# Half-wise softmax inversion and output projection, with the routing steps placed differently in the vector engine's attention loop

A Trainium2 kernel in raw Bass, reviewed for correctness before it was run.

## The reference

~~~python
import numpy as np
import jax
import jax.numpy as jnp
def _softmax(x, axis=-1):
    return jax.nn.softmax(x, axis=axis)
def _gelu(x):
    return jax.nn.gelu(x, approximate=True)
def _silu(x):
    return jax.nn.silu(x)
def _sigmoid(x):
    return jax.nn.sigmoid(x)
def _layernorm(x, axis=-1, eps=1e-05):
    m = jnp.mean(x, axis=axis, keepdims=True)
    v = jnp.var(x, axis=axis, keepdims=True)
    return (x - m) / jnp.sqrt(v + eps)
def _scatter_add(tgt, idx, src, axis=0):
    return tgt.at[idx].add(src)
def _segment_sum(src, seg, n):
    return jax.ops.segment_sum(src, seg, n)
kernel_name = 'mk_flamingo_gated_d1_seqx_r8_32e749'
def setup_inputs(seed: int=0):
    np.random.seed(seed)
    _w = jnp.asarray
    def _rec_inputs():
        import jax
        import jax.numpy as jnp
        _rk = jax.random.key(seed)
        x = 7.22e-05 + 1 * jax.random.normal(jax.random.fold_in(_rk, 1), (16, 256, 128), jnp.float32)
        _lenS = 256 - jax.random.randint(jax.random.fold_in(_rk, 7), (16,), 0, max(1, 256 // 4) + 1, jnp.int32)
        _lenS2 = 64 - jax.random.randint(jax.random.fold_in(_rk, 8), (16,), 0, max(1, 64 // 4) + 1, jnp.int32)
        _ctx_1024P = jax.random.normal(jax.random.fold_in(_rk, 11), (16, 16, 128), jnp.float32)
        _ctx_1024c = jax.random.dirichlet(jax.random.fold_in(_rk, 511), 0.3 * jnp.ones((16,), jnp.float32), (16, 64))
        _ctx_1024t = jnp.einsum('bsk,bkd->bsd', _ctx_1024c, _ctx_1024P)
        _ctx_1024t = _ctx_1024t * jax.lax.rsqrt(jnp.mean(jnp.square(_ctx_1024t)) + 1e-12) * 0.953939
        ctx_1024 = 4.13588e-05 + 0.999923 * (_ctx_1024t + 0.3 * jax.random.normal(jax.random.fold_in(_rk, 611), (16, 64, 128), jnp.float32))
        _validS = jnp.arange(256)[None, :] < _lenS[:, None]
        _validS2 = jnp.arange(64)[None, :] < _lenS2[:, None]
        _causal = jnp.tril(jnp.ones((256, 256), dtype=bool))
        mask_1x1xSxS2_ik0 = jnp.where(jnp.broadcast_to(_validS2[0:1, None, None, :], (1, 1, 256, 64)), 0, 1).astype(jnp.int32)
        _g = jax.random.normal(jax.random.fold_in(_rk, 9001), (2, 1), jnp.float32)
        _g = jnp.sign(_g) * jnp.maximum(jnp.abs(_g), 1.0) + (_g == 0) * 1.0
        g_xattn = _g[0]
        g_ffn = _g[1]
        return (x, ctx_1024, mask_1x1xSxS2_ik0, g_xattn, g_ffn)
    x, ctx_1024, mask_1x1xSxS2_ik0, g_xattn, g_ffn = _rec_inputs()
    def _L0_xattn_setup():
        import jax, jax.numpy as jnp
        import numpy as np
        import math
        D_MODEL = 128
        N_HEADS = 16
        D_K = D_MODEL // N_HEADS
        B, S = (4, 256)
        key = jax.random.key(seed)
        ks = jax.random.split(key, 11)
        sc = 1.0 / math.sqrt(D_MODEL)
        inp = {'q': jax.random.normal(ks[0], (B, S, D_MODEL), jnp.float32), 'k': jax.random.normal(ks[1], (B, S, D_MODEL), jnp.float32), 'v': jax.random.normal(ks[2], (B, S, D_MODEL), jnp.float32), 'mask': jnp.tril(jnp.ones((S, S), jnp.int32))[None, None], 'wq': jax.random.normal(ks[3], (D_MODEL, D_MODEL), jnp.float32) * sc, 'bq': jnp.zeros((D_MODEL,), jnp.float32), 'wk': jax.random.normal(ks[4], (D_MODEL, D_MODEL), jnp.float32) * sc, 'bk': jnp.zeros((D_MODEL,), jnp.float32), 'wv': jax.random.normal(ks[5], (D_MODEL, D_MODEL), jnp.float32) * sc, 'bv': jnp.zeros((D_MODEL,), jnp.float32), 'wo': jax.random.normal(ks[6], (D_MODEL, D_MODEL), jnp.float32) * sc, 'bo': jnp.zeros((D_MODEL,), jnp.float32)}
        return inp
    _L0_xattn_all = _L0_xattn_setup()
    _L0_xattn_in = {k: v for k, v in _L0_xattn_all.items() if k in ('wq', 'bq', 'wk', 'bk', 'wv', 'bv', 'wo', 'bo')}
    del _L0_xattn_all
    def _L0_ffn_setup():
        import jax, jax.numpy as jnp
        import numpy as np
        DIM = 128
        HIDDEN = 512
        E = 8
        B, S = (2, 512)
        key = jax.random.key(seed)
        ks = jax.random.split(key, 8)
        sd = 1.0 / np.sqrt(DIM)
        sh = 1.0 / np.sqrt(HIDDEN)
        return {'x': jax.random.normal(ks[0], (B, S, DIM), dtype=jnp.float32), 'router_w': jax.random.uniform(ks[1], (DIM, E), jnp.float32, -sd, sd), 'router_b': jax.random.uniform(ks[2], (E,), jnp.float32, -sd, sd), 'w1': jax.random.uniform(ks[3], (E, DIM, 2 * HIDDEN), jnp.float32, -sd, sd), 'b1': jax.random.uniform(ks[4], (E, 2 * HIDDEN), jnp.float32, -sd, sd), 'w2': jax.random.uniform(ks[5], (E, HIDDEN, DIM), jnp.float32, -sh, sh), 'b2': jax.random.uniform(ks[6], (E, DIM), jnp.float32, -sh, sh)}
    _L0_ffn_all = _L0_ffn_setup()
    _L0_ffn_in = {k: v for k, v in _L0_ffn_all.items() if k in ('router_w', 'router_b', 'w1', 'b1', 'w2', 'b2')}
    del _L0_ffn_all
    return {'x': x, 'ctx_1024': ctx_1024, 'mask_1x1xSxS2_ik0': mask_1x1xSxS2_ik0, 'g_xattn': g_xattn, 'g_ffn': g_ffn, 'L0_xattn_wq': _L0_xattn_in['wq'], 'L0_xattn_bq': _L0_xattn_in['bq'], 'L0_xattn_wk': _L0_xattn_in['wk'], 'L0_xattn_bk': _L0_xattn_in['bk'], 'L0_xattn_wv': _L0_xattn_in['wv'], 'L0_xattn_bv': _L0_xattn_in['bv'], 'L0_xattn_wo': _L0_xattn_in['wo'], 'L0_xattn_bo': _L0_xattn_in['bo'], 'L0_ffn_router_w': _L0_ffn_in['router_w'], 'L0_ffn_router_b': _L0_ffn_in['router_b'], 'L0_ffn_w1': _L0_ffn_in['w1'], 'L0_ffn_b1': _L0_ffn_in['b1'], 'L0_ffn_w2': _L0_ffn_in['w2'], 'L0_ffn_b2': _L0_ffn_in['b2']}
def reference(x, ctx_1024, mask_1x1xSxS2_ik0, g_xattn, g_ffn, L0_xattn_wq, L0_xattn_bq, L0_xattn_wk, L0_xattn_bk, L0_xattn_wv, L0_xattn_bv, L0_xattn_wo, L0_xattn_bo, L0_ffn_router_w, L0_ffn_router_b, L0_ffn_w1, L0_ffn_b1, L0_ffn_w2, L0_ffn_b2):
    import jax
    import jax.numpy as jnp
    def _L0_xattn_ref(q, k, v, mask, wq, bq, wk, bk, wv, bv, wo, bo):
        import jax, jax.numpy as jnp
        import numpy as np
        import math
        D_MODEL = 128
        N_HEADS = 16
        D_K = D_MODEL // N_HEADS
        B, S = (4, 256)
        b = q.shape[0]
        def split_heads(x):
            return x.reshape(b, -1, N_HEADS, D_K).transpose(0, 2, 1, 3)
        qh = split_heads(q @ wq + bq)
        kh = split_heads(k @ wk + bk)
        vh = split_heads(v @ wv + bv)
        scores = jnp.einsum('bhqd,bhkd->bhqk', qh, kh) / math.sqrt(D_K)
        scores = jnp.where(mask == 0, jnp.float32(-1000000000.0), scores)
        attn = jax.nn.softmax(scores, axis=-1)
        ctx = jnp.einsum('bhqk,bhkd->bhqd', attn, vh)
        ctx = ctx.transpose(0, 2, 1, 3).reshape(b, -1, D_MODEL)
        return ctx @ wo + bo
    def _L0_ffn_ref(x, router_w, router_b, w1, b1, w2, b2):
        import jax, jax.numpy as jnp
        import numpy as np
        DIM = 128
        HIDDEN = 512
        E = 8
        B, S = (2, 512)
        logits = jnp.einsum('bsd,de->bse', x, router_w) + router_b
        probs = jax.nn.softmax(logits, axis=-1)
        top1 = jnp.argmax(probs, axis=-1)
        out = jnp.zeros_like(x)
        for i in range(E):
            h = jnp.einsum('bsd,df->bsf', x, w1[i]) + b1[i]
            a, g = jnp.split(h, 2, axis=-1)
            y = jnp.einsum('bsh,hd->bsd', a * jax.nn.sigmoid(g), w2[i]) + b2[i]
            out = out + jnp.where((top1 == i)[..., None], y, 0.0)
        return out
    x = x + jnp.tanh(g_xattn[0]) * _L0_xattn_ref(_layernorm(x, axis=-1), ctx_1024, ctx_1024, mask_1x1xSxS2_ik0, L0_xattn_wq, L0_xattn_bq, L0_xattn_wk, L0_xattn_bk, L0_xattn_wv, L0_xattn_bv, L0_xattn_wo, L0_xattn_bo)
    x = x + jnp.tanh(g_ffn[0]) * _L0_ffn_ref(_layernorm(x, axis=-1), L0_ffn_router_w, L0_ffn_router_b, L0_ffn_w1, L0_ffn_b1, L0_ffn_w2, L0_ffn_b2)
    return x
_drawn_inputs = setup_inputs
def setup_inputs(seed=0):
    import zlib
    import numpy as np
    out = dict(_drawn_inputs(seed))
    spreads = {'L0_xattn_bq': (0.0, 0.1),
     'L0_xattn_bk': (0.0, 0.8),
     'L0_xattn_bv': (0.0, 0.1),
     'L0_xattn_bo': (0.0, 0.1)}
    factors = {'L0_ffn_b1': 4.347}
    for name, (base, spread) in spreads.items():
        noise = np.random.default_rng([zlib.crc32(name.encode()), seed]).standard_normal(out[name].shape)
        drawn = base * np.exp(spread * noise) if base else spread * noise
        out[name] = jnp.asarray(drawn.astype(out[name].dtype))
    for name, factor in factors.items():
        out[name] = (out[name] * factor).astype(out[name].dtype)
    return out
~~~

## The kernel before

This version passed the check below.

Parts that the change does not touch are left out, as marked.

~~~python
from contextlib import ExitStack
import concourse.bass as bass
from concourse import mybir
ALU = mybir.AluOpType
ACT = mybir.ActivationFunctionType
AX = mybir.AxisListType
F32 = mybir.dt.float32
F32R = mybir.dt.float32r
BF16 = mybir.dt.bfloat16
I32 = mybir.dt.int32
P = 128
MASKED = -(2.0 ** 100)
def need(eng, sem, value):
    if isinstance(value, int) and value <= 0:
        return
    eng.wait_ge(sem, value)
def gated_xattn_moe(nc, x, ctx_in, mask, g_xattn, g_ffn, wq, bq, wk, bk, wv, bv, wo, bo,
                    router_w, router_b, w1, b1, w2, b2, out):
    B, S, D = x.shape
    C = ctx_in.shape[1]
    H = 16
    DK = D // H
    E = router_w.shape[1]
    F2 = w1.shape[2]
    F = F2 // 2
    FB = F // P
    TB = S // P
    T = B * TB
    N = B * S
    G = 4
    HG = H // G
    SLOT = P // G
    H2 = H // 2
    PAIRS = H // 2
    SCALE = float(DK) ** -0.5
    EPS = 1e-5
    CH = 4
    CT = T // CH
    NF = 4
    FP = NF // 2
    SG = 4
    KB = B // 2
    ROW = 2 * D + 8
    REGION = N + P
    FT = T + E - 1
    SPARE = FT - T
    ROWS = E * REGION + SPARE * P
    NO_TOKEN = 2 * N
    GT = 4 * TB
    GROUPS = [(0, 3), (3, 6), (6, 9), (9, 11), (11, 13), (13, 16)]
    LAST_GROUP = len(GROUPS) - 1
    EARLY = 3
    ET = GROUPS[EARLY][1] * TB
    T1 = (ET * P - E * (P - 1)) // P
    T2 = FT - T1
    routed_by = {}
    for n, (b0, b1_) in enumerate(GROUPS):
        for b in range(b0, b1_):
            routed_by[b] = n
    LATE = B - 4
    logits_at = {b: b + (3 if b < LATE else 2) for b in range(B)}
    choose_at = [logits_at[b_end - 1] for b0, b_end in GROUPS]
    place_at = [n + 1 for n in choose_at]
    choose_at[LAST_GROUP] = place_at[LAST_GROUP] = B + 9
    routed = nc.dram_tensor("routed_rows", (ROWS, ROW), F32, kind="Internal").ap()
    pad_block = routed[E * REGION:E * REGION + P, :].rearrange("(a b) r -> a (b r)", a=16)
    out_rows = out.rearrange("b s d -> (b s) d")
    with ExitStack() as stack:
        def sb(name, shape, dt=F32):
            return stack.enter_context(nc.sbuf_tensor("sb_" + name, shape, dt))
        def sem(name):
            return stack.enter_context(nc.semaphore(name))
# ... lines 73 to 131 left out
        pT = sb("pT", [P, G, 2, S])
        inv = sb("inv", [P, S])
        oT = sb("oT", [P, S])
        hold = sb("hold", [1, 1])
        st2 = sb("st2", [P, TB, 6])
# ... lines 137 to 156 left out
        NR = T1
# ... lines 158 to 182 left out
        def bank(name, n=1):
            return stack.enter_context(nc.psum_tensor("ps_" + name, [P, n * 512], F32))
        psA = bank("A", 2)
        psB = [bank(f"B{g}") for g in range(G)]
        psO = bank("O")
        psY = bank("Y")
        shift_parts = shift[:, :, :].rearrange("p t (g x) -> p t g x", g=G)
# ... lines 190 to 209 left out
        a_psum, a_max, shift_hi, shift_ready, shift_psum, sm_ready = (
            sem(n) for n in ("a_psum", "a_max", "shift_hi", "shift_ready", "shift_psum", "sm_ready"))
        b_psum, p_ready, pv_done, inv_ready, o_ready = (
            sem(n) for n in ("b_psum", "p_ready", "pv_done", "inv_ready", "o_ready"))
        wo_psum, xb_ready, x2_ready, st2_done, mv2_ready, rstd2_ready, h_ready = (
            sem(n) for n in ("wo_psum", "xb_ready", "x2_ready", "st2_done", "mv2_ready", "rstd2_ready", "h_ready"))
        sigmoid_set = sem("sigmoid_set")
        t2_psum, t2_evac, lg_psum, lg_ready = (sem(n) for n in ("t2_psum", "t2_evac", "lg_psum", "lg_ready"))
# ... lines 218 to 228 left out
        W_IN = 8 * 16
        W_PARTS = 4
        W_BIG = (2 * W_PARTS + 1) * 16
        IDENT = 2
        CONSTANTS = 14
        FIRST = -1
# ... lines 235 to 300 left out
        def _(pool):
# ... lines 302 to 323 left out
            def rstd(c):
                t0, t1 = c * SG, (c + 1) * SG
                pool.wait_ge(stats_done, 2 * t1)
                need(pool, rstd_ready, 2 * c)
                pool.tensor_scalar(neg1[:, 0:SG], mv1[:, t0:t1, 0], -1.0, None, ALU.mult).then_inc(rstd_step, 1)
                pool.tensor_scalar(ve1[:, 0:SG], mv1[:, t0:t1, 1], EPS, None, ALU.add).then_inc(rstd_step, 1)
                pool.wait_ge(rstd_step, 2 * c + 2)
                pool.tensor_tensor(rstd1[:, t0:t1], ve1[:, 0:SG], minus_half[:, 0:SG], ALU.pow).then_inc(rstd_ready, 1)
                pool.wait_ge(rstd_ready, 2 * c + 1)
                pool.tensor_tensor(nmr1[:, t0:t1], neg1[:, 0:SG], rstd1[:, t0:t1], ALU.mult).then_inc(rstd_ready, 1)
            def add_bias(b):
                pool.wait_ge(bo_ready, 1)
# ... lines 336 to 349 left out
            def rstd_2(b):
# ... lines 351 to 353 left out
                need(pool, rstd2_ready, 2 * b)
                pool.tensor_scalar(neg2[:, :], mv2[:, par, :, 0], -1.0, None, ALU.mult).then_inc(rstd2_step, 1)
                pool.tensor_scalar(ve2[:, :], mv2[:, par, :, 1], EPS, None, ALU.add).then_inc(rstd2_step, 1)
                pool.wait_ge(rstd2_step, 2 * b + 2)
                pool.tensor_tensor(rstd2[:, par, :], ve2[:, :], minus_half[:, 0:TB], ALU.pow).then_inc(rstd2_ready, 1)
                pool.wait_ge(rstd2_ready, 2 * b + 1)
                pool.tensor_tensor(nmr2[:, par, :], neg2[:, :], rstd2[:, par, :], ALU.mult).then_inc(rstd2_ready, 1)
            for c in range(4):
                rstd(c)
# ... lines 363 to 365 left out
            for i in range(0, B):
# ... lines 367 to 372 left out
                if 0 < i < B - 1:
                    rstd_2(i - 1)
                for n, (b0, b_end) in enumerate(GROUPS):
                    if place_at[n] == i and n <= EARLY:
                        ready = b_end * TB
                if i == B - 1:
                    pool.wait_ge(p_ready, G * (B - 1) + 1)
# ... lines 380 to 389 left out
                if i == 5:
                    pool.wait_ge(w_big, W_BIG)
                    pool.wait_ge(tanh_done, 1)
                    pool.tensor_scalar(b2_g[:, :, :].rearrange("p e d -> p (e d)"),
                                       b2_g[:, :, :].rearrange("p e d -> p (e d)"), tanh_g[:, 1:2], None, ALU.mult)\
                        .then_inc(b2_ready, 1)
            while sent < ready:
# ... lines 397 to 441 left out
        def _(act):
# ... lines 443 to 468 left out
            def turn_out(j):
                act.wait_ge(t_psum, j + 1)
                act.activation(turned[:, j % 2, :], (psO, psY)[j % 2][:, :], ACT.Copy).then_inc(t_evac, 1)
            def rows_out(b):
                act.wait_ge(t_psum, turned_by(b))
                act.wait_ge(q_psum, turned_by(b) - 2)
                act.activation(turned[:, b % 2, 0:S], psB[1][:, S:2 * S], ACT.Copy).then_inc(t_evac, 1)
            def queries(j):
                act.wait_ge(q_psum, j + 1)
                act.activation(qT[:, 2 * j:2 * j + 2, :].rearrange("p b s -> p (b s)"),
                               (psA, psO)[j % 2][:, 0:512], ACT.Identity, bias=b_q[:, 0:1]).then_inc(q_ready, 1)
            def queries_out(b):
                act.wait_ge(q_psum, turned_by(b))
# ... lines 482 to 618 left out
        def _(dve):
# ... lines 620 to 648 left out
            dve.tensor_copy(ctxT[:, 0:8, :, :],
                            psO[:, :].rearrange("p (b c) -> p b c", b=8)[:, :, None, :].to_broadcast([P, 8, 2, C])).then_inc(ctx_evac, 1)
            dve.wait_ge(mask_sem, 16)
            dve.tensor_scalar(mask_b[:, :, :, :], mask_i[:, :, None, :].to_broadcast([P, TB, 2, C]), 0.0, MASKED,
                              ALU.is_equal, ALU.mult).then_inc(mask_dve, 1)
            def statistics(c):
                t0, t1 = c * SG, (c + 1) * SG
# ... lines 656 to 665 left out
            def normalize(j):
                dve.wait_ge(rstd_ready, 2 * j + 1)
                for k in range(0, 4, 2):
                    t = 4 * j + k
                    dve.tensor_scalar(xh[:, j % 2, k, :], xr[:, t, 0:D], mv1[:, t, 0:1], rstd1[:, t:t + 1],
                                      ALU.subtract, ALU.mult).then_inc(xh_dve, 1)
            def keys4(c, h):
                dve.wait_ge(k_evac, c + 1)
                dve.tensor_scalar(k4[:, KB * c:KB * c + KB, h, :], kT[:, KB * c:KB * c + KB, :], head4[:, h:h + 1], None,
                                  ALU.mult).then_inc(k4_ready, 1)
            def keys8(c, h):
                dve.wait_ge(k_evac, c + 1)
                dve.tensor_scalar(k8[:, KB * c:KB * c + KB, h, :], kT[:, KB * c:KB * c + KB, :], head8[:, h:h + 1], None,
                                  ALU.mult).then_inc(k8_dve, 1)
            statistics(0)
            dve.wait_ge(wv_sem, 16)
            for k in range(2):
                dve.tensor_copy(w_vp[:, :].rearrange("p (g k r) -> p g k r", k=2, r=16)[:, :, k, :],
                                w_v[:, :].rearrange("p (g k r) -> p g k r", k=2, r=16)[:, :, 1 - k, :])\
                    .then_inc(wv_swapped, 1)
            statistics(1)
            dve.wait_ge(mask_psum, 1)
            dve.tensor_copy(maskT[:, :], psM16[:, 0:S]).then_inc(mask_evac, 1)
            for h in range(HG, H2):
                keys8(0, h)
            normalize(0)
            statistics(2)
            keys4(0, 0)
            keys4(0, 1)
            normalize(1)
            keys4(0, 2)
            keys4(0, 3)
            dve.tensor_copy(tile_0[:, :, :], tile_i[:, :, :]).then_inc(const_dve, 1)
            queries(0)
            keys4(1, 0)
            def biases():
                dve.wait_ge(w_in, W_IN)
                dve.tensor_copy(b_vb[:, :], b_v[:, 0:1].to_broadcast([P, P])).then_inc(bv_ready, 1)
            def output_bias():
                dve.wait_ge(bo_psum, 1)
                dve.tensor_tensor(bo_g[:, :], psO[:, P:2 * P], b_o[:, :], ALU.add).then_inc(bo_sum, 1)
                dve.tensor_copy(b1T[:, :, :].rearrange("p e k -> p (e k)"), psO[:, 0:E * F2 // P])\
                    .then_inc(b1_ready, 1)
                dve.wait_ge(bo_sum, 1)
                dve.wait_ge(tanh_done, 1)
                dve.tensor_scalar(bo_g[:, :], bo_g[:, :], tanh_g[:, 0:1], None, ALU.mult).then_inc(bo_ready, 1)
            dve.wait_ge(const_dve, 12)
            def invert(b):
                dve.wait_ge(pv_done, b + 1)
                need(dve, o_ready, b)
                dve.reciprocal(inv[:, :], psO[:, S:2 * S]).then_inc(inv_ready, 1)
                dve.wait_ge(inv_ready, b + 1)
                need(dve, wo_psum, b)
                dve.tensor_tensor(oT[:, :], psO[:, 0:S], inv[:, :], ALU.mult).then_inc(o_ready, 1)
            def maximum(b, t):
                dve.wait_ge(a_psum, TB * b + t + 1)
                dve.tensor_reduce(top[:, b % 2, t, :], psA[:, :].rearrange("p (h k) -> p h k", k=C), AX.X,
                                  ALU.max).then_inc(a_max, 1)
            def add_residual(b):
                dve.wait_ge(wo_psum, b + 1)
                dve.wait_ge(xb_ready, b + 1)
                dve.scalar_tensor_tensor(out=xr[:, TB * b:TB * (b + 1), 0:D],
                                         in0=psY[:, 0:S].rearrange("p (t d) -> p t d", d=D),
                                         scalar=tanh_g[:, 0:1], in1=xr[:, TB * b:TB * (b + 1), 0:D],
                                         op0=ALU.mult, op1=ALU.add).then_inc(x2_ready, 1)
            def statistics2(b):
                dve.wait_ge(x2_ready, b + 1)
                for k in range(TB):
                    dve.bn_stats(st2[:, k, :], xr[:, TB * b + k, 0:D]).then_inc(st2_done, 1)
            def moments2(b):
                dve.wait_ge(st2_done, TB * (b + 1))
                need(dve, rstd2_ready, 2 * (b - 1))
                for k in range(TB):
                    dve.bn_aggr(mv2[:, b % 2, k, :], st2[:, k, :]).then_inc(mv2_ready, 1)
            def shift_high(b):
                dve.wait_ge(a_max, TB * (b + 1))
                need(dve, shift_psum, b)
                if b == 0:
                    dve.wait_ge(shift_zero, 1)
                dve.tensor_scalar(shift_parts[:, :, :, 0:HG], tops[:, b % 2, :, :, :], -1.0, None, ALU.mult)\
                    .then_inc(shift_hi, 1)
            def shift_low(b):
                dve.wait_ge(shift_hi, b + 1)
                dve.scalar_tensor_tensor(out=shift_parts[:, :, :, HG:2 * HG], in0=tops[:, b % 2, :, :, :], scalar=-1.0,
                                         in1=shift_parts[:, :, :, 0:HG], op0=ALU.mult, op1=ALU.subtract)\
                    .then_inc(shift_ready, 1)
            def choose(n):
                b0, b_end = GROUPS[n]
                t0, t1 = b0 * TB, b_end * TB
                nt = t1 - t0
                r = 7 * n
                dve.wait_ge(lg_ready, b_end)
                dve.tensor_tensor(lg[:, 0:nt, :], lg_raw[:, t0:t1, :], b_r[:, None, :].to_broadcast([P, nt, E]), ALU.add)\
                    .then_inc(route_dve, 1)
# ... lines 760 to 764 left out
                dve.wait_ge(route_dve, r + 3)
                dve.tensor_tensor(lrev[:, 0:nt, :], leq[:, 0:nt, :], rev_expert[:, None, :].to_broadcast([P, nt, E]),
                                  ALU.mult).then_inc(route_dve, 1)
                dve.wait_ge(route_dve, r + 4)
                dve.tensor_reduce(lbest[:, 0:nt], lrev[:, 0:nt, :], AX.X, ALU.max).then_inc(route_dve, 1)
                dve.wait_ge(route_dve, r + 5)
                dve.tensor_tensor(onehot[:, t0:t1, :], lrev[:, 0:nt, :], lbest[:, 0:nt, None].to_broadcast([P, nt, E]),
                                  ALU.is_equal).then_inc(onehot_ready, 1)
            def place(n):
                b0, b_end = GROUPS[n]
                t0, t1 = b0 * TB, b_end * TB
                nt = t1 - t0
                r = 7 * n
                dve.wait_ge(rank_psum, n + 1)
                need(dve, region_ready, n)
                dve.tensor_tensor(slot[:, 0:nt, :], rank_bank(n)[:, 0:nt * E].rearrange("p (t e) -> p t e", e=E),
                                  region0[:, None, :].to_broadcast([P, nt, E]), ALU.add).then_inc(route_dve, 1)
                dve.wait_ge(route_dve, r + 6)
                dve.tensor_tensor(region0[:, :], rank_bank(n)[:, nt * E:(nt + 1) * E], region0[:, :], ALU.add)\
                    .then_inc(region_ready, 1)
                dve.tensor_tensor(slot1[:, 0:nt, :], slot[:, 0:nt, :], onehot[:, t0:t1, :], ALU.mult).then_inc(route_dve, 1)
                dve.wait_ge(route_dve, r + 7)
                with nc.allow_low_precision(reason="row numbers: integers below 2**24"):
                    dve.tensor_reduce(pos[:, t0:t1], slot1[:, 0:nt, :], AX.X, ALU.add).then_inc(pos_ready, 1)
            for i in range(FIRST, B - 1):
                if has(i - 1):
                    invert(i - 1)
                if has(i + 1):
                    maximum(i + 1, 0)
                if i == FIRST:
                    queries(1)
                    biases()
                if i == 0:
                    output_bias()
                    statistics(3)
                if has(i - 1):
                    add_residual(i - 1)
                    statistics2(i - 1)
                    moments2(i - 1)
                for n, (b0, b_end) in enumerate(GROUPS):
                    if place_at[n] == i:
                        place(n)
                if has(i + 1):
                    maximum(i + 1, 1)
                if has(i + 1):
                    shift_high(i + 1)
                    shift_low(i + 1)
                if i == FIRST:
                    for h in range(1, HG):
                        keys4(1, h)
                    for h in range(HG, H2):
                        keys8(1, h)
                if 0 <= i < 4:
                    statistics(4 + i)
                for n, (b0, b_end) in enumerate(GROUPS):
                    if choose_at[n] == i:
                        choose(n)
            chain = [0]
            def link(ins):
                chain[0] += 1
                ins.then_inc(table_dve, 1)
                dve.wait_ge(table_dve, chain[0])
            def first_table():
                link(dve.tensor_tensor(count_i, region0[0:1, :], region_first[0:1, :], ALU.subtract))
                link(dve.tensor_scalar(count_i, count_i, -P, None, ALU.bitwise_and))
                link(dve.tensor_copy(full, count_i))
                link(dve.tensor_tensor_scan(cum, full, zero_e[:, :], 0.0, ALU.add, ALU.add))
                link(dve.tensor_scalar(jump, full, -1.0, float(REGION), ALU.mult, ALU.add))
                link(dve.tensor_tensor(past[:, 0:T1, :], tile_0[:, 0:T1, :], cum[:, None, :].to_broadcast([1, T1, E]), ALU.is_ge))
                link(dve.tensor_tensor(jumps[:, 0:T1, :], past[:, 0:T1, :], jump[:, None, :].to_broadcast([1, T1, E]), ALU.mult))
                with nc.allow_low_precision(reason="expert numbers: integers below 8"):
                    dve.tensor_reduce(tile_expert[:, 0:T1], past[:, 0:T1, :], AX.X, ALU.add).then_inc(table1_ready, 1)
                link(dve.tensor_reduce(r_sum[:, 0:T1], jumps[:, 0:T1, :], AX.X, ALU.add))
                dve.tensor_tensor(tile_row[:, 0:T1], tile_0[:, 0:T1, 0], r_sum[:, 0:T1], ALU.add).then_inc(table1_ready, 1)
            def tiles_taken():
                link(dve.tensor_tensor(part, full, cum, ALU.subtract))
                link(dve.tensor_scalar(part, part, float(T1 * P), 0.0, ALU.add, ALU.max))
                dve.memset(taken[:, E:E + 1], 0.0).then_inc(table_dve, 1)
                chain[0] += 1
                link(dve.tensor_tensor(taken[:, 0:E], part, full, ALU.min))
                link(dve.tensor_tensor(step_e, taken[:, 1:E + 1], taken[:, 0:E], ALU.subtract))
                link(dve.tensor_scalar(step_e, step_e, float(REGION), None, ALU.add))
            def tiles_left():
                link(dve.scalar_tensor_tensor(out=count_i, in0=region0[0:1, :], scalar=float(P - 1), in1=region_first[0:1, :],
                                              op0=ALU.add, op1=ALU.subtract))
                link(dve.tensor_scalar(count_i, count_i, -P, None, ALU.bitwise_and))
                link(dve.tensor_tensor(full, count_i, taken[:, 0:E], ALU.subtract))
                link(dve.tensor_tensor_scan(cum2, full, zero_e[:, :], 0.0, ALU.add, ALU.add))
                link(dve.tensor_tensor(jump2, step_e, full, ALU.subtract))
            def second_table():
                link(dve.tensor_tensor(past[:, :, :], tile_0[:, :, :], cum2[:, None, :].to_broadcast([1, T2, E]), ALU.is_ge))
                link(dve.tensor_tensor(jumps[:, :, :], past[:, :, :], jump2[:, None, :].to_broadcast([1, T2, E]), ALU.mult))
                link(dve.tensor_reduce(e_sum, past[:, :, :], AX.X, ALU.add))
            def second_rows():
                link(dve.tensor_reduce(r_sum, jumps[:, :, :], AX.X, ALU.add))
                dve.tensor_scalar(tile_expert[:, T1:FT], e_sum, float(E - 1), None, ALU.min).then_inc(table_ready, 1)
                dve.scalar_tensor_tensor(out=tile_row[:, T1:FT], in0=r_sum, scalar=taken[:, 0:1], in1=tile_0[:, :, 0],
# ... lines 862 to 870 left out
            def gate(t):
# ... lines 872 to 875 left out
                for f in range(FB):
                    dve.wait_ge(sig_ready, FB * t + f + 1)
                    dve.scalar_tensor_tensor(
                        out=hid[:, k, f * P:(f + 1) * P], in0=up_bank(k)[:, f * P:(f + 1) * P],
                        scalar=b1T[:, bass.ds(e, 1), f:f + 1].rearrange("p o f -> p (o f)"),
                        in1=sig[:, k, f * P:(f + 1) * P], op0=ALU.add, op1=ALU.mult).then_inc(hid_ready, 1)
            def finish(t):
                k = t % NR
                dve.wait_ge(y_psum, t + 1)
                dve.wait_ge(res_ready, t + 1)
                need(dve, stored[k], 16 * (t // NR))
                dve.scalar_tensor_tensor(out=fo[:, k, :], in0=(psO, psY)[t % 2][:, 0:D], scalar=tanh_g[:, 1:2],
                                         in1=fr[:, k, 0:D], op0=ALU.mult, op1=ALU.add).then_inc(fo_ready[k], 1)
            invert(B - 2)
            first_table()
# ... lines 891 to 896 left out
            moments2(B - 2)
            place(LAST_GROUP - 1)
            invert(B - 1)
            gate(0)
            coming = expert(2)
            for t in range(FT):
# ... lines 903 to 915 left out
                if t == 4:
                    choose(LAST_GROUP)
                if t == 5:
                    place(LAST_GROUP)
                    dve.wait_ge(region_ready, LAST_GROUP + 1)
                    dve.tensor_copy(pad_i[:, :], region0[0:1, :]).then_inc(pad_ready, 1)
# ... lines 922 to 929 left out
        def _(pe):
            pe.wait_ge(const_pool, IDENT)
            pe.wait_ge(ctx_sem, 16)
            for c in range(2):
                for k in range(4):
                    last = pe.transpose((psO, psY)[c][:, k * P:(k + 1) * P], ctx_sb[:, 4 * c + k, :], ident[:, :])
                last.then_inc(ctx_psum, 1)
            def project_keys(c):
# ... lines 938 to 949 left out
            def turn_in(j):
                pe.wait_ge(xh_dve, 2 * (j + 1))
                pe.wait_ge(xh_act, 2 * (j + 1))
                for k in range(4):
                    last = pe.transpose((psO, psY)[j % 2][:, k * P:(k + 1) * P], xh[:, j % 2, k, :], ident[:, :])
                last.then_inc(t_psum, 1)
            def project(j):
                pe.wait_ge(t_evac, j + 1)
                pe.wait_ge(k_evac, 1)
                pe.matmul((psA, psO)[j % 2][:, 0:512], w_q[:, :], turned[:, j % 2, :], start=True, stop=True)\
                    .then_inc(q_psum, 1)
            def project_values(c):
# ... lines 962 to 969 left out
            def biases():
                pe.wait_ge(w_in, W_IN)
                pe.wait_ge(bv_ready, 1)
                pe.wait_ge(q_ready, FP)
                pe.transpose(psO[:, 0:E * F2 // P], b1_in_rows[:, :], ident[0:E * F2 // P, 0:E * F2 // P])
                pe.matmul(psO[:, P:2 * P], b_vb[:, :], w_o[:, :], start=True, stop=True).then_inc(bo_psum, 1)
            def turn_rows(b):
                pe.wait_ge(xh_act, 2 * turned_by(b))
# ... lines 978 to 985 left out
            def maxima(b, t):
# ... lines 987 to 993 left out
                for hf in range(2):
                    r = slice(C * hf, C * hf + C)
                    pe.matmul(psA[:, hf * 512:(hf + 1) * 512], qm[r, b, t * P:(t + 1) * P],
                              k8[r, b, :, :].rearrange("p h k -> p (h k)"), start=True, stop=False,
                              tile_position=(C * hf, 0))
                for hf in range(2):
                    r = slice(C * hf, C * hf + C)
                    last = pe.matmul(psA[:, hf * 512:(hf + 1) * 512], maskT[r, t * P:(t + 1) * P],
                                     identb[r, None, C * hf:C * hf + C].to_broadcast([C, H2, C]), start=False, stop=True,
                                     tile_position=(C * hf, 0))
                last.then_inc(a_psum, 1)
            def scores(b):
                need(pe, p_ready, G * b)
                need(pe, lg_ready, sum(at < b for at in logits_at.values()))
                need(pe, t2_evac, b - 2)
                need(pe, region_ready, sum(at < b for at in place_at))
                if b == 0:
                    pe.wait_ge(v_ready, 8)
                if streamed(b + 2):
                    pe.wait_ge(q_ready, turned_by(b + 2))
                if streamed(b + 3):
                    pe.wait_ge(t_evac, turned_by(b + 3))
                pe.wait_ge(q_ready, in_pair(b))
                pe.wait_ge(k4_ready, HG * (b // KB + 1))
                for k in range(2):
                    for g in (3, 0, 2, 1):
                        r = slice(SLOT * g, SLOT * g + SLOT)
                        pe.matmul(psB[g][:, k * S:(k + 1) * S], k4[r, b, 2 * k:2 * k + 2, :].rearrange("p h k -> p (h k)"),
                                  qT[r, b, :], start=(k == 0), stop=False, tile_position=(SLOT * g, 0),
                                  skip_group_check=True)
            def masks(b):
                for g in range(G):
                    r = slice(C * (g % 2), C * (g % 2) + C)
                    pe.matmul(psB[g][:, :], key_cols[r, :], maskT[r, None, :].to_broadcast([C, 2, S]), start=False, stop=False,
                              tile_position=(C * (g % 2), 0), skip_group_check=True)
            def subtract_maxima(b):
                pe.wait_ge(sm_ready, b + 1)
                for k in range(2):
                    for g in range(G):
                        r = slice(SLOT * g, SLOT * g + SLOT)
                        last = pe.matmul(psB[g][:, k * S:(k + 1) * S], shift_cols[r, k, :], sm[r, b % 2, :], start=False,
                                         stop=(k == 1), tile_position=(SLOT * g, 0), skip_group_check=True)
                        if k == 1:
                            last.then_inc(b_psum, 1)
            def values(b, c):
                pe.wait_ge(p_ready, G * (b + 1))
                need(pe, o_ready, b)
                if b == 0:
                    pe.wait_ge(one_ready, 5)
                    pe.wait_ge(bo_sum, 1)
                    pe.wait_ge(b1_ready, 1)
                for k in range(2):
                    for g in range(G):
                        c0 = 32 - 32 * k
                        kept = (v_st[:, b, g, c0:c0 + 32], v_one[:, c0:c0 + 32])[c]
                        last = pe.matmul(psO[SLOT * g:SLOT * g + SLOT, c * S:(c + 1) * S], kept, pT[:, g, k, :],
                                         start=(k == 0), stop=(k == 1), tile_position=(0, SLOT * g))
                return last
            def output(b):
                pe.wait_ge(o_ready, b + 1)
                need(pe, sm_ready, min(b + 2, B))
                if b == B - 1:
                    pe.wait_ge(x2_ready, b)
                for t in range(TB):
                    last = pe.matmul(psY[:, t * D:(t + 1) * D], oT[:, t * P:(t + 1) * P], w_o[:, :], start=True, stop=True)
                last.then_inc(wo_psum, 1)
            def turn2(b):
                pe.wait_ge(h_ready, TB * (b + 1))
                need(pe, p_ready, min(G * (b + 2) + 2, G * B))
                if b >= B - 2:
                    pe.wait_ge(lg_ready, b)
                for k in range(TB):
                    last = pe.transpose(turn2_bank(b)[:, k * P:(k + 1) * P], xr[:, TB * b + k, D:2 * D], ident[:, :])
                last.then_inc(t2_psum, 1)
            def logits(b):
                pe.wait_ge(t2_evac, b + 1)
                need(pe, p_ready, min(G * logits_at[b] + 1, G * B))
                need(pe, lg_ready, b)
                for k in range(TB):
                    last = pe.matmul(psB[0][:, k * E:(k + 1) * E], h2T[:, b % 2, k * P:(k + 1) * P], w_r[:, :],
                                     start=True, stop=True)
                last.then_inc(lg_psum, 1)
            def ranks(n):
                b0, b_end = GROUPS[n]
                t0, t1 = b0 * TB, b_end * TB
                nt = t1 - t0
                pe.wait_ge(onehot_ready, n + 1)
                need(pe, region_ready, n)
                need(pe, p_ready, min(G * place_at[n] + 3, G * B))
                if n == LAST_GROUP:
                    pe.wait_ge(lg_ready, B)
                pe.matmul(rank_bank(n)[:, 0:nt * E], before[:, :], onehot[:, t0:t1, :], start=True, stop=False,
                          skip_group_check=True)
                for k in range(nt):
                    w = nt - k
                    last = pe.matmul(rank_bank(n)[:, (k + 1) * E:(nt + 1) * E], ones_b[:, :],
                                     onehot[:, t0 + k:t0 + k + 1, :].to_broadcast([P, w, E]), start=False, stop=(k == nt - 1),
                                     skip_group_check=True)
                last.then_inc(rank_psum, 1)
            def shifts(b):
                pe.wait_ge(shift_ready, b + 1)
                need(pe, x2_ready, b - 1)
                for t in range(TB):
                    last = pe.transpose(psY16[:, t * P:(t + 1) * P], shift[:, t, :], identb[:, :])
                last.then_inc(shift_psum, 1)
# ... lines 1099 to 1115 left out
            for i in range(FIRST, B):
# ... lines 1117 to 1128 left out
                if has(i + 1):
                    maxima(i + 1, 1)
                for n, (b0, b_end) in enumerate(GROUPS):
                    if place_at[n] == i:
                        ranks(n)
                if has(i):
                    values(i, 1)
                    values(i, 0).then_inc(pv_done, 1)
                if has(i - 2) and logits_at[i - 2] == i:
                    logits(i - 2)
                if has(i + 1):
                    scores(i + 1)
                    masks(i + 1)
                    shifts(i + 1)
                if i == FIRST:
                    biases()
                if has(i + 2):
                    maxima(i + 2, 0)
            pe.wait_ge(table1_ready, 2)
            pe.wait_ge(w_big, W_BIG)
            def turn(t):
                j = t % NR
                pe.wait_ge(row_in[j], 16 * (t // NR + 1))
                need(pe, fx_ready, t)
                if t == 0:
                    pe.wait_ge(t2_evac, B - 2)
                pe.transpose(psB[1][:, 0:P], fr[:, j, D:2 * D], ident[:, :]).then_inc(fx_psum, 1)
            def up(t):
                k = t % 2
                pe.wait_ge(fx_ready, t + 1)
                pe.wait_ge(w1_ready, t + 1)
                pe.wait_ge(w1_act, min(t + 1, T1))
                need(pe, hid_ready, FB * (t - 1))
                if t == 0:
                    pe.wait_ge(a_max, TB * B)
                if t == 1:
                    pe.wait_ge(region_ready, LAST_GROUP)
                for c, done in ((1, g_psum), (0, a_psum2)):
                    for f in range(FB):
                        o = c * F + f * P
                        last = pe.matmul((up_bank, gate_bank)[c](k)[:, f * P:(f + 1) * P], w_1s[:, k, o:o + P], fxT[:, k, :], start=True, stop=True)
                    last.then_inc(done, 1)
            def down(t):
                k = t % 2
                e = pe.value_load(tile_expert[0:1, t:t + 1], min_val=0, max_val=E - 1)
                if t == 0:
                    pe.wait_ge(o_ready, B)
                if t == 1:
                    pe.wait_ge(x2_ready, B)
                if t >= 2:
                    pe.wait_ge(fo_ready[(t - 2) % NR], (t - 2) // NR + 1)
                for f in range(FB):
                    pe.wait_ge(hid_ready, FB * t + f + 1)
                    last = pe.matmul((psO, psY)[k][:, 0:D], hid[:, k, f * P:(f + 1) * P],
                                     w_2[:, bass.ds(e, 1), f:f + 1, :], start=(f == 0), stop=(f == FB - 1))
                last.then_inc(y_psum, 1)
            pe.wait_ge(a_max, TB * B)
            spins(10, psA)
            turn(0)
            turn(1)
            up(0)
            for t in range(FT):
                if t == 0:
                    output(B - 1)
                if t + 1 < FT:
                    up(t + 1)
                if t + 2 < FT:
                    turn(t + 2)
                if t == 0:
                    turn2(B - 2)
                if t == 1:
                    logits(B - 2)
                if t == 2:
                    turn2(B - 1)
                if t == 3:
                    logits(B - 1)
                if t == 5:
                    ranks(LAST_GROUP)
                if t == T1:
                    pe.wait_ge(table_ready, 2)
                down(t)
_INS = ['x', 'ctx_1024', 'mask_1x1xSxS2_ik0', 'g_xattn', 'g_ffn', 'L0_xattn_wq', 'L0_xattn_bq', 'L0_xattn_wk',
        'L0_xattn_bk', 'L0_xattn_wv', 'L0_xattn_bv', 'L0_xattn_wo', 'L0_xattn_bo', 'L0_ffn_router_w',
        'L0_ffn_router_b', 'L0_ffn_w1', 'L0_ffn_b1', 'L0_ffn_w2', 'L0_ffn_b2']
def kernel(**inputs):
    import numpy as _np
    import concourse.bacc as _bacc
# ... lines 1216 to 1219 left out
    for name in _INS:
        a = _np.ascontiguousarray(inputs[name])
        arrays[f"in_{name}_dram"] = a
        args.append(nc.dram_tensor(f"in_{name}_dram", a.shape, _mybir.dt.from_np(a.dtype), kind="ExternalInput").ap())
    shape = inputs['x'].shape
    out = nc.dram_tensor("out_0_dram", shape, _mybir.dt.float32, kind="ExternalOutput").ap()
# ... lines 1226 to 1229 left out
~~~

## The change

The softmax normalisation and the output projection are pipelined at the grain of one 128-query half. VectorE inverts and scales one half, counts it on `o_ready`, and TensorE can start that half's projection while the second half is still in work. In the same loop the expert choice is issued earlier, so one-hot rows are available sooner. The placement of ranked rows is moved behind the shift computation, so that the maxima and shifts the next scores depend on are not held up.

~~~diff
--- before.py
+++ after.py
@@ -711,13 +711,15 @@
                 dve.tensor_scalar(bo_g[:, :], bo_g[:, :], tanh_g[:, 0:1], None, ALU.mult).then_inc(bo_ready, 1)
             dve.wait_ge(const_dve, 12)
             def invert(b):
                 dve.wait_ge(pv_done, b + 1)
-                need(dve, o_ready, b)
-                dve.reciprocal(inv[:, :], psO[:, S:2 * S]).then_inc(inv_ready, 1)
-                dve.wait_ge(inv_ready, b + 1)
-                need(dve, wo_psum, b)
-                dve.tensor_tensor(oT[:, :], psO[:, 0:S], inv[:, :], ALU.mult).then_inc(o_ready, 1)
+                need(dve, o_ready, TB * b)
+                for t in range(TB):
+                    q = slice(t * P, (t + 1) * P)
+                    dve.reciprocal(inv[:, q], psO[:, S + t * P:S + (t + 1) * P]).then_inc(inv_ready, 1)
+                    dve.wait_ge(inv_ready, TB * b + t + 1)
+                    need(dve, wo_psum, b)
+                    dve.tensor_tensor(oT[:, q], psO[:, q], inv[:, q], ALU.mult).then_inc(o_ready, 1)
             def maximum(b, t):
                 dve.wait_ge(a_psum, TB * b + t + 1)
                 dve.tensor_reduce(top[:, b % 2, t, :], psA[:, :].rearrange("p (h k) -> p h k", k=C), AX.X,
                                   ALU.max).then_inc(a_max, 1)
@@ -801,25 +803,25 @@
                     add_residual(i - 1)
                     statistics2(i - 1)
                     moments2(i - 1)
                 for n, (b0, b_end) in enumerate(GROUPS):
-                    if place_at[n] == i:
-                        place(n)
+                    if choose_at[n] == i:
+                        choose(n)
                 if has(i + 1):
                     maximum(i + 1, 1)
                 if has(i + 1):
                     shift_high(i + 1)
                     shift_low(i + 1)
+                for n, (b0, b_end) in enumerate(GROUPS):
+                    if place_at[n] == i:
+                        place(n)
                 if i == FIRST:
                     for h in range(1, HG):
                         keys4(1, h)
                     for h in range(HG, H2):
                         keys8(1, h)
                 if 0 <= i < 4:
                     statistics(4 + i)
-                for n, (b0, b_end) in enumerate(GROUPS):
-                    if choose_at[n] == i:
-                        choose(n)
             chain = [0]
             def link(ins):
                 chain[0] += 1
                 ins.then_inc(table_dve, 1)
@@ -1036,9 +1038,9 @@
                         if k == 1:
                             last.then_inc(b_psum, 1)
             def values(b, c):
                 pe.wait_ge(p_ready, G * (b + 1))
-                need(pe, o_ready, b)
+                need(pe, o_ready, TB * b)
                 if b == 0:
                     pe.wait_ge(one_ready, 5)
                     pe.wait_ge(bo_sum, 1)
                     pe.wait_ge(b1_ready, 1)
@@ -1049,13 +1051,13 @@
                         last = pe.matmul(psO[SLOT * g:SLOT * g + SLOT, c * S:(c + 1) * S], kept, pT[:, g, k, :],
                                          start=(k == 0), stop=(k == 1), tile_position=(0, SLOT * g))
                 return last
             def output(b):
-                pe.wait_ge(o_ready, b + 1)
                 need(pe, sm_ready, min(b + 2, B))
                 if b == B - 1:
                     pe.wait_ge(x2_ready, b)
                 for t in range(TB):
+                    pe.wait_ge(o_ready, TB * b + t + 1)
                     last = pe.matmul(psY[:, t * D:(t + 1) * D], oT[:, t * P:(t + 1) * P], w_o[:, :], start=True, stop=True)
                 last.then_inc(wo_psum, 1)
             def turn2(b):
                 pe.wait_ge(h_ready, TB * (b + 1))
@@ -1171,9 +1173,9 @@
             def down(t):
                 k = t % 2
                 e = pe.value_load(tile_expert[0:1, t:t + 1], min_val=0, max_val=E - 1)
                 if t == 0:
-                    pe.wait_ge(o_ready, B)
+                    pe.wait_ge(o_ready, TB * B)
                 if t == 1:
                     pe.wait_ge(x2_ready, B)
                 if t >= 2:
                     pe.wait_ge(fo_ready[(t - 2) % NR], (t - 2) // NR + 1)
~~~

## The check

The check is the build for the chip, then a run in the instruction-level simulator with its race detector on. The run must end, and the outputs must be finite and agree with the reference within bounds. The ways it can end:

A. it passes
B. a data race: two accesses to the same memory (SBUF, PSUM or DRAM) that nothing orders, a PSUM bank conflict among them
C. a semaphore race: a wait that different increments can meet, or an increment or clear that is not ordered with a wait and can change what the wait sees
D. deadlock or hang: instructions wait on each other for ever, whether the build finds the cycle, the simulator stops, or the run times out
E. NaN or inf turns up in an output or on the way
F. wrong values: finite, but they differ from the reference by more than the check allows
G. a read of memory that was never written or still holds another tile's data, or an access out of bounds
H. the build refuses the kernel: no space, an operand or instruction that the hardware rules do not allow, or a check of the builder such as low-precision accumulation
I. the chip stops the program with an error

## The review, before the run

Numbers used: B=16, S=256, TB=2, G=4, FIRST=-1. The vector loop `range(FIRST, B - 1)` runs trips -1 to 14.

**`o_ready` counts.** `invert(b)` now adds two per batch. Each visible wait was rescaled:
- `need(dve, o_ready, TB * b)` in `invert` and the matching wait in `values`.
- `TB * b + t + 1` inside `output`.
- `TB * B` in `down(0)`.

The second `output` matmul waits for the full count, so everything after it is ordered as before. A leftover old-scale wait in code not shown would be too weak, which is a small risk.

**`inv`, `inv_ready`.** Each reciprocal is followed by `dve.wait_ge(inv_ready, TB * b + t + 1)`. Only VectorE is seen to increment it, so the count is exact. Reuse of `inv` is covered by the `o_ready` wait at the top.

**`oT`.** Both halves are written after `need(dve, wo_psum, b)`, so the previous projection has finished reading. TensorE reading half 0 while VectorE writes half 1 touches disjoint columns.

**PSUM.** During the overlap VectorE reads `psO` and TensorE writes `psY`, which are different banks. `values(b+1)` waits for both halves before it overwrites `psO`. `output` keeps its `sm_ready` wait, and `shifts` still holds back on `x2_ready`.

**Cross-engine cycles from moving `choose`.** `choose` waits for `lg_ready`, which now stands ahead of `maximum(i + 1, 1)` and `shift_low(i + 1)`. TensorE issues the logits before `scores(i + 1)`. `scores` already waited for all `lg_ready` up to trip i, ahead of `shifts(i + 1)`. The logits evacuation therefore cannot depend on that later shift, and no cycle arises here.

**Cross-engine cycles from moving `place`.** `scores(i + 1)` waits for `region_ready`. `place` needs only `rank_psum`, issued earlier in the TensorE trip, and `shift_low` needs maxima that are also issued earlier. This is safe too.

**`route_dve`: the least trusted place.** `choose` and `place` share one counter with absolute targets based on `r = 7 * n`. By those targets `choose` contributes five increments and `place` two (`r + 6`, `r + 7`). The targets hold only for the order choose(0), place(0), choose(1), place(1), and so on.

The schedule is:
- `logits_at[b]` is b+3 for b<12 and b+2 from b=12.
- Group ends minus one are 2, 5, 8, 10, 12, so `choose_at` is 5, 8, 11, 13, 14.
- `place_at` is 6, 9, 12, 14, 15.
- The last group is handled in the tail.

On trip 14 both `place(3)` and `choose(4)` are due. The old text ran `place` first and `choose` at the end of the trip, which gave the required order. The new text runs the `choose_at` loop before `maximum(i + 1, 1)` and the `place_at` loop after `shift_low`, so `choose(4)` precedes `place(3)`.

Entering trip 14, groups 0 to 2 have given 21 and `choose(3)` five, for a total of 26. `choose(4)` has r=28 and assumes 28 on entry. Its `lg` addition brings the counter to 27. Even if both elided steps ran, the counter would be 29 at the visible `dve.wait_ge(route_dve, r + 3)`, which wants 31. The elided waits presumably block sooner, with r+1=29 against 27.

The two missing increments come from `place(3)`, later in the same in-order VectorE stream. The vector loop shown is the only place that issues it, so VectorE waits on itself for ever.

The rest then stops: `maximum(15, 1)`, the shifts for batch 15 and `region_ready` 4 never happen. TensorE stalls at `scores(15)`, which needs `region_ready` 4. Earlier trips never have both steps due, so the kernel runs normally until trip 14.

**Other.** Slices, shapes and dtypes in the split are plain halves, and the arithmetic is unchanged. `onehot` and `pos` are indexed by absolute tile.

Chances: A 3, B 3, C 1, D 90, E 0.5, F 1, G 0.5, H 0.5, I 0.5.

Forecast: D

## The result

The version deadlocked.

~~~text
DeadlockException: Deadlock detected!
simulate(): machine quiescent with 11 timeline(s) still parked — deadlock:
  core 0 I-1152: parked on SemWait { wait: SyncWait { sync_type: semaphore, id: 179, ant_name: Some("pos_ready"), wait_mode: sem_ge_imm, wait_value: Some(4), wait_reg: None }, receive_overhead_ns: 8 }
  core 0 I-2562: parked on SemWait { wait: SyncWait { sync_type: semaphore, id: 155, ant_name: Some("shift_psum"), wait_mode: sem_ge_imm, wait_value: Some(16), wait_reg: None }, receive_overhead_ns: 4 }
  core 0 I-5169: parked on SemWait { wait: SyncWait { sync_type: semaphore, id: 174, ant_name: Some("route_dve"), wait_mode: sem_ge_imm, wait_value: Some(29), wait_reg: None }, receive_overhead_ns: 7 }
  core 0 I-5171: parked on DeviceAcquire { device: Engine { engine: DVE, component: WAIT_STAGE }, role: OTHER, parts: DeviceParts { mask: 65535, mode: 0 } }
  core 0 I-5173: parked on DeviceAcquire { device: Engine { engine: DVE, component: WAIT_STAGE }, role: OTHER, parts: DeviceParts { mask: 65535, mode: 0 } }
  core 0 I-5175: parked on DeviceAcquire { device: Engine { engine: DVE, component: WAIT_STAGE }, role: OTHER, parts: DeviceParts { mask: 65535, mode: 0 } }
  core 0 I-5177: parked on DeviceAcquire { device: Engine { engine: DVE, component: WAIT_STAGE }, role: OTHER, parts: DeviceParts { mask: 65535, mode: 0 } }
  core 0 I-5179: parked on DeviceAcquire { device: Engine { engine: DVE, component: WAIT_STAGE }, role: OTHER, parts: DeviceParts { mask: 65535, mode: 0 } }
  core 0 I-5181: parked on DeviceAcquire { device: Engine { engine: DVE, component: WAIT_STAGE }, role: OTHER, parts: DeviceParts { mask: 65535, mode: 0 } }
  core 0 I-86: parked on SemWait { wait: SyncWait { sync_type: semaphore, id: 155, ant_name: Some("shift_psum"), wait_mode: sem_ge_imm, wait_value: Some(16), wait_reg: None }, receive_overhead_ns: 0 }
  core 0 I-9232: parked on SemWait { wait: SyncWait { sync_type: semaphore, id: 178, ant_name: Some("region_ready"), wait_mode: sem_ge_imm, wait_value: Some(4), wait_reg: None }, receive_overhead_ns: 12 }
  Core 0: DVE waits for an instruction of its own.
  Core 0: DVE is stuck at I-5169 (TensorReduce, kernel.py:763): route_dve (Sem174) is 27 and must be >= 29. DVE I-5169 (TensorReduce, kernel.py:763) would add 1, but DVE is stuck at it; 14 more instructions would add to it.
  Core 0: PE is stuck at I-9232 (EventSemaphore, just before kernel.py:1023): region_ready (Sem178) is 3 and must be >= 4. DVE I-5189 (TensorTensor, kernel.py:785) would add 1, but comes 11 instructions after I-5169, where DVE is stuck; 2 more instructions would add to it.
[cut]
~~~

## The repair

A later version passed the same check. Against the failing version:

~~~diff
--- before.py
+++ after.py
@@ -798,35 +798,38 @@
                     biases()
                 if i == 0:
                     output_bias()
                     statistics(3)
                 if has(i - 1):
                     add_residual(i - 1)
                     statistics2(i - 1)
                     moments2(i - 1)
                 for n, (b0, b_end) in enumerate(GROUPS):
-                    if choose_at[n] == i:
+                    if choose_at[n] == i and b_end <= LATE:
                         choose(n)
                 if has(i + 1):
                     maximum(i + 1, 1)
                 if has(i + 1):
                     shift_high(i + 1)
                     shift_low(i + 1)
                 for n, (b0, b_end) in enumerate(GROUPS):
                     if place_at[n] == i:
                         place(n)
                 if i == FIRST:
                     for h in range(1, HG):
                         keys4(1, h)
                     for h in range(HG, H2):
                         keys8(1, h)
                 if 0 <= i < 4:
                     statistics(4 + i)
+                for n, (b0, b_end) in enumerate(GROUPS):
+                    if choose_at[n] == i and b_end > LATE:
+                        choose(n)
             chain = [0]
             def link(ins):
                 chain[0] += 1
                 ins.then_inc(table_dve, 1)
                 dve.wait_ge(table_dve, chain[0])
             def first_table():
                 link(dve.tensor_tensor(count_i, region0[0:1, :], region_first[0:1, :], ALU.subtract))
                 link(dve.tensor_scalar(count_i, count_i, -P, None, ALU.bitwise_and))
                 link(dve.tensor_copy(full, count_i))
~~~

## Which parts matter

Each of these was run through the same check:

- only the part of the repair at lines 807 to 807 (from `if choose_at[n] == i:`) of the failing version: deadlocked, as before
- only the part of the repair at lines 824 to 824 (from `chain = [0]`) of the failing version: deadlocked, as before

## Why

**The shared counter.** `choose(n)` and `place(n)` both run on VectorE and both count on `route_dve`. Each uses absolute targets built from `r = 7 * n`. `choose` adds five to the counter, and `place` adds two, for the `slot` and `slot1` instructions. The visible waits `r + 3`, `r + 4`, `r + 5`, `r + 6` and `r + 7` fit that count. The targets are right only if the groups run as `choose(0)`, `place(0)`, `choose(1)`, `place(1)` and so on.

**The schedule.** `LATE` is 12, so `logits_at[b]` is b+3 below batch 12 and b+2 from there. `choose_at` is 5, 8, 11, 13, 14 and `place_at` is 6, 9, 12, 14, 15; the last group is handled in the tail. The step from 3 to 2 brings group 4's choice onto the trip of group 3's placement. Trip 14 is the only loop trip where both are due.

**The code order.** Before the change, the `place_at` loop came earlier in the trip and the `choose_at` loop came last. After it, the `choose_at` loop stands before `maximum(i + 1, 1)` and the `place_at` loop stands after `shift_low(i + 1)`. On trip 14 the waiter, `choose(4)`, therefore comes first, and the holder, `place(3)`, comes later in the same instruction stream.

**The arithmetic.**
- Groups 0 to 2 have added 21 and `choose(3)` five, so the counter enters trip 14 at 26.
- The `lg` addition of `choose(4)` makes it 27.
- For n = 4, r is 28. The next instruction, a reduction in lines left out of the listing, waits for 29, which is r + 1.
- The tool prints exactly this: "route_dve (Sem174) is 27 and must be >= 29".
- The two missing increments are those of `place(3)`, behind the blocked instruction. The tool says "DVE waits for an instruction of its own."
- The "14 more instructions would add to it" also fit: three left in `choose(4)`, two in `place(3)`, two in `place(4)`, five in `choose(5)` and two in `place(5)`.

**What follows from it.** `place(3)` would have raised `region_ready` to 4. TensorE is stopped just before kernel.py:1023 with that semaphore at 3. This is `scores(15)`, whose wait counts the `place_at` values below 15, which are four. `shifts(15)` comes after `scores(15)`, so `shift_psum` never reaches 16; `pos_ready`, which `place(3)` would also raise, never reaches 4. These are consequences.

**The repair.** Its first condition, `b_end <= LATE`, keeps groups 0 to 3 in the early loop. Its second loop, `b_end > LATE`, issues the choice of group 4 after the `place_at` loop. On trip 14 `place(3)` then brings the counter to 28 before `choose(4)` starts. This restores the order that the targets need, so it cures the fault.

Both parts are needed, as the runs decide. With only the second, the early `choose(4)` is still there and, by the code, blocks at the same wait. With only the first, `choose(4)` is not issued at all; by the code `ranks(4)` then lacks `onehot_ready` 5 and `place(4)` lacks `rank_psum` 5. The reports of these two runs are not printed, so their stopping points are not settled.

The half-wise `invert`, the rescaled `o_ready` waits and the per-half wait in `output` are unchanged by the repair and pass with it. They have nothing to do with the deadlock. Leaving `place` in its old position, with the early `choose` after it, should also keep the order (not run).

## On a chip

It would hang a chip too: the "TensorE: Matmul & The Clock Gate" page of the Trainium skill states that the VectorE queue is strict FIFO, so `place(3)` could not overtake the blocked reduction. The "Debugging Trainium Hangs" page of the Trainium skill counts waits that can never be satisfied among the causes of kernel hangs. No run on a chip is shown.

## The review in hindsight

The review was right in letter and cause. The deciding step was to write out `choose_at` and `place_at` in numbers, find that on "trip 14 both `place(3)` and `choose(4)` are due", and then compare the new textual order of the two loops with the order that `r = 7 * n` presumes.

It then counted the semaphore into the trip, 26 and after one addition 27, and inferred from the pattern of visible waits that the left-out lines would block at "r+1=29 against 27". The tool reported those two numbers. It also foresaw that TensorE would stop at `scores(15)` for want of `region_ready` 4.

It first asked whether the moved waits could close a cycle between engines, and settled that from the TensorE order. It did not stop there: the real cycle lies within one engine, and the counter arithmetic shows it. No real flaw appears.

## What to carry to other kernels

When blocks of code on one engine share a semaphore with absolute targets, the targets fix the order of the blocks. Before moving such a block, list the trips on which each block is due and look for a trip where two coincide; there the order within the trip decides. Count the semaphore into that trip and check that every increment a wait needs stands earlier in the same in-order stream. An uneven schedule, such as one whose offset changes near the end of the loop, can confine the fault to a single late trip.
